# A change to a kernel

A Trainium2 kernel in raw Bass. Each change is traced through the code before it is run; then its result is given, and at the end why.

## The inputs

From the reference program:

~~~python
kernel_name = 'mk_vit_tower_d1_tok_img512_r4_0f24f9'
~~~

The reference program's inputs, by name, type and shape:

~~~text
x: float32 [64, 3, 196, 196]
L0_tok_W: float32 [128, 588]
L0_tok_b: float32 [128]
L0_tok_token: float32 [1, 128]
L0_tok_pos: float32 [197, 128]
L0_attn_Wk: float32 [128, 128]
L0_attn_bk: float32 [128]
L0_attn_Wv: float32 [128, 128]
L0_attn_bv: float32 [128]
L0_attn_Wq: float32 [128, 128]
L0_attn_bq: float32 [128]
L0_attn_Wo: float32 [128, 128]
L0_attn_bo: float32 [128]
L0_ffn_r_w1: float32 [128, 32]
L0_ffn_r_b1: float32 [32]
L0_ffn_r_w2: float32 [32, 3]
L0_ffn_r_b2: float32 [3]
L0_ffn_wq0: float32 [128, 128]
L0_ffn_wk0: float32 [128, 128]
L0_ffn_wv0: float32 [128, 128]
L0_ffn_wo0: float32 [128, 128]
L0_ffn_wq1: float32 [128, 128]
L0_ffn_wk1: float32 [128, 64]
L0_ffn_wv1: float32 [128, 64]
L0_ffn_wo1: float32 [128, 128]
L0_ffn_wq2: float32 [128, 128]
L0_ffn_wk2: float32 [128, 16]
L0_ffn_wv2: float32 [128, 16]
L0_ffn_wo2: float32 [128, 128]
~~~

## The kernel

This version passes the check below. Parts that the changes do not touch are left out, as marked.

~~~python
from contextlib import ExitStack
import concourse.bass as bass
from concourse import mybir
B, C, H, P, D = 64, 3, 196, 14, 128
N = H // P
S = N * N + 1
T = (S + 1) // 2
SP = 2 * T
IN = C * P * P
HEADS, DK = 8, 16
KV = (8, 4, 1)
ROWS = C * P
SHIFTS = 3
STEPS = (P + SHIFTS - 1) // SHIFTS
KROWS = SHIFTS * ROWS
HALVES = 2
LINES = N // HALVES
SPOTS = LINES * N
LR, DECAY, EPS = 0.1, 0.9, 1e-05
RING = 16
BATCH = 4
SPLIT = 4
PAIRS = HEADS // 2
SIDE = SPLIT * DK
CHUNK = 2 * SP
# ... lines 26 to 28 left out
ALU = mybir.AluOpType
ACT = mybir.ActivationFunctionType
AX = mybir.AxisListType
class Image:
    def __init__(self, round_, ring):
        self.round, self.ring = round_, ring
    @property
    def i(self):
        return self.round * RING + self.ring
    def back(self, lag):
        return Image(self.round + (self.ring - lag) // RING, (self.ring - lag) % RING)
    def exists(self):
        return not isinstance(self.round, int) or 0 <= self.i < B
    def has(self, earlier):
        return not isinstance(self.round, int) or self.i >= earlier
    def use(self, places):
        return self.round * (RING // places) + self.ring // places + 1
def run_slots(slot, lag):
    for n in range(B + lag):
        slot(Image(n // RING, n % RING))
def two(ap):
    return ap.rearrange("p (t e) -> p t e", t=2)
def column(of):
    return of.rearrange("(d a) -> d a", a=1)
def keys(kt):
    return T if kt == 0 else S - T
PACKED, GATHERED, PATCHED, TURNED, ADDED, ROUTED = 1, 2, 3, 4, 5, 9
PROJECTED, STACKED, MAXED, TOPPED, MIXING, ENDING, STORED = 10, 11, 12, 13, 14, 15, 16
IMGS, TURNS = 4, 8
HEAD = 3
def tower(nc, ins, out):
    with ExitStack() as ctx:
        sb = lambda name, shape, dt=F32: ctx.enter_context(nc.sbuf_tensor(name, shape, dt))
        sem = lambda name: ctx.enter_context(nc.semaphore(name))
        image = ins["x"]
        ident = sb("ident", [128, 128])
# ... lines 65 to 68 left out
        w_raw = [sb(f"w_raw{c}", [D, D]) for c in "qkv"]
        b_raw = [sb(f"b_raw{c}", [D, 1]) for c in "qkv"]
        w_bias = [sb(f"w_bias{c}", [D, D]) for c in "qkv"]
        w_shift = sb("w_shift", [D, 3])
        wo_attn, w_kq, w_vo = sb("wo_attn", [D, D]), sb("w_kq", [D, D]), sb("w_vo", [D, D])
        steps_i, steps_f = sb("steps_i", [T, 3], I32), sb("steps_f", [T, 3])
        decay, powers = sb("decay", [T, 3]), sb("powers", [T, 3])
        power_wide, causal = sb("power_wide", [T, 2, T]), sb("causal", [T, SP])
# ... lines 77 to 89 left out
        x1t, zt, ut = sb("x1t", [D, SP]), sb("zt", [D, SP]), sb("ut", [D, SP])
# ... lines 91 to 97 left out
        h1 = [sb(f"h1_{j}", [T, 2, D]) for j in range(RING)]
# ... lines 99 to 121 left out
        ps = ctx.enter_context(nc.psum_tensor("ps", [128, 8, 512], F32))
        M0, E0, CX, CY, CZ, CW = 0, 2, 4, 5, 6, 7
        w_rows_in, tok_in, attn_in, ffn_in = sem("w_rows_in"), sem("tok_in"), sem("attn_in"), sem("ffn_in")
        pool_step, dve_step, pe_step, dve_inner = sem("pool_step"), sem("dve_step"), sem("pe_step"), sem("dve_inner")
# ... lines 126 to 128 left out
        img_padded, pads_ready, x_pads_ready, half_ready = (
            sem(x) for x in ("img_padded", "pads_ready", "x_pads_ready", "half_ready"))
        picks_ready, halves_set, ones_set, sets_built, w1_ready = (
            sem(x) for x in ("picks_ready", "halves_set", "ones_set", "sets_built", "w1_ready"))
# ... lines 133 to 141 left out
        u_done, u_ready, out_done, h1_ready = (sem(x) for x in ("u_done", "u_ready", "out_done", "h1_ready"))
# ... lines 143 to 154 left out
        top_turned, top_ready = sem("top_turned"), sem("top_ready")
# ... lines 156 to 158 left out
        IMG_DMAS, GATHER_DMAS, STACK_DMAS = 16 * C, 16 * SHIFTS, 16 * SPLIT
        block = ctx.enter_context(nc.Block())
        def batch_of(b):
            return b.round * (RING // BATCH) + b.ring // BATCH + 1
        @block.sync
        def _(sp):
            sp.dma_start(w_rows[:, :], ins["L0_tok_W"]).then_inc(w_rows_in, 16)
            sp.wait_ge(img_padded, 2)
            def gather(b):
                sp.wait_ge(packed_ready, b.i + 1)
                if b.has(2):
                    sp.wait_ge(patches_done, b.i - 1)
                for g in range(SHIFTS):
                    steps = min(STEPS, P - g * STEPS)
                    sp.dma_start(cols[b.ring % 2][g::SHIFTS, :, 0:steps, :],
                                 packed[b.ring % 2][:, g * STEPS:g * STEPS + steps, :]).then_inc(gathered[b.ring % 2], 16)
            def stack_up(b):
                sp.wait_ge(lo_ready, b.i + 1)
                if b.has(4):
                    sp.wait_ge(e_done, 8 * b.i - 24)
                for s, (q_half, k_half) in enumerate(((0, 2), (0, 3), (1, 2), (1, 3))):
                    sp.dma_start(stack[b.ring % 4][s:2 * SIDE:SPLIT, :, :, :].bitcast(F32),
                                 qk[b.ring % 2][:, q_half:k_half + 1:k_half - q_half, :].bitcast(F32)
                                 ).then_inc(stacked[b.ring % 4], 16)
            def store(b):
                sp.wait_ge(h2_ready, b.i + 1)
                for t in range(2):
                    sp.dma_start(out[bass.ds(b.i, 1), t * T:t * T + keys(t), :].rearrange("a s e -> (a s) e"),
                                 h1[b.ring][0:keys(t), t, :]).then_inc(stored[b.ring], 16)
            def load(b):
                if b.has(IMGS):
                    sp.wait_ge(packed_ready, b.i - IMGS + 1)
                for c in range(C):
                    sp.dma_start(img[b.ring % IMGS][c * P * HALVES:(c + 1) * P * HALVES, :],
                                 image[b.i, c, :, :].rearrange("(i p) w -> p i w", p=P)).then_inc(img_in[b.ring % IMGS], 16)
            def ffn_weights(i):
                set_of = sets[:, i * 4 * D:(i + 1) * 4 * D].rearrange("p (w e) -> p w e", w=4)
                sp.dma_start(raw[i][0][:, :], ins[f"L0_ffn_wq{i}"]).then_inc(ffn_in, 16)
                sp.dma_start(raw[i][1][:, :], ins[f"L0_ffn_wk{i}"]).then_inc(ffn_in, 16)
                v_to = set_of[:, 2, :] if KV[i] == HEADS else raw[i][2][:, :]
                sp.dma_start(v_to, ins[f"L0_ffn_wv{i}"]).then_inc(ffn_in, 16)
                sp.dma_start(set_of[:, 3, :], ins[f"L0_ffn_wo{i}"]).then_inc(ffn_in, 16)
            def routing_weights():
                for to, name in ((r_w1, "r_w1"), (r_w2, "r_w2")):
                    sp.dma_start(to[:, :], ins[f"L0_ffn_{name}"]).then_inc(ffn_in, 16)
                sp.dma_start(r_b1[:, :], column(ins["L0_ffn_r_b1"])).then_inc(ffn_in, 16)
                sp.dma_start(r_b2[:, :], ins["L0_ffn_r_b2"].rearrange("(a k) -> a k", a=1)).then_inc(ffn_in, 16)
            def slot(n):
                plan = [(gather, n.back(GATHERED)), (stack_up, n.back(STACKED)), (store, n.back(STORED)), (load, n)]
                for step, b in plan:
                    if b.exists():
                        step(b)
                if 2 <= n.i < 2 + len(KV):
                    ffn_weights(n.i - 2)
                if n.i == 2 + len(KV):
                    routing_weights()
            run_slots(slot, STORED)
            for j in range(RING):
                sp.wait_ge(stored[j], 32 * B // RING)
        @block.gpsimd
        def _(pool):
            nc.gpsimd.memset(ident[:, :], 0.0).then_inc(pool_step, 1)
            nc.gpsimd.iota(steps_i[:, 0:2], pattern=[[T, 2]], base=0, channel_multiplier=1).then_inc(pool_step, 1)
            nc.gpsimd.iota(steps_i[:, 2:3], pattern=[[0, 1]], base=-1, channel_multiplier=-1).then_inc(pool_step, 1)
# ... lines 223 to 258 left out
            def weights_of(b):
                which = pool.value_load(choice[0:1, b.ring:b.ring + 1], min_val=0, max_val=len(KV) - 1)
                return pool.snap(which * 4 * D)
# ... lines 262 to 275 left out
            def copy_v(b):
                first_column = weights_of(b)
                if b.has(2):
                    pool.wait_ge(v_done, b.i - 1)
                if b.has(4):
                    pool.wait_ge(fin_done, b.i - 3)
                nc.gpsimd.tensor_copy(wv_in[b.ring % 2][:, :],
                                      sets[:, bass.ds(first_column + 2 * D, D)]).then_inc(wv_copied, 1)
                nc.gpsimd.tensor_copy(wo_in[b.ring % 4][:, :],
                                      sets[:, bass.ds(first_column + 3 * D, D)]).then_inc(wo_copied, 1)
            def spread2(b):
                pool.wait_ge(mv2_done, b.i + 1)
                nc.gpsimd.tensor_tensor(var2[:, :], mv2[:, :, 1], eps[:, :], ALU.add).then_inc(var2_done, 1)
                pool.wait_ge(var2_done, b.i + 1)
                if b.has(1):
                    pool.wait_ge(norm2_done, b.i)
                nc.gpsimd.tensor_tensor(rstd2[:, :], var2[:, :], half[:, :], ALU.pow).then_inc(rstd2_done, 1)
                if b.i + ADDED >= MAXED:
                    normalise2(b)
            def normalise2(b):
                pool.wait_ge(rstd2_done, b.i + 1)
                pool.wait_ge(turned2, b.i)
                for t in range(2):
                    last = nc.gpsimd.tensor_scalar(xhat2[:, t, :], h1[b.ring][:, t, :], mv2[:, t, 0:1], rstd2[:, t:t + 1],
                                                   ALU.subtract, ALU.mult)
                last.then_inc(norm2_done, 1)
# ... lines 302 to 318 left out
            def keep_h0(b):
                pool.wait_ge(attn_in, 16 * 9)
                pool.wait_ge(h0_ready, b.i + 1)
                if b.has(RING):
                    pool.wait_ge(stored[b.ring], 32 * b.round)
                nc.gpsimd.tensor_tensor(h1[b.ring][:, :, :], two(h0[:, :]), bo_rows[:, :, :], ALU.add).then_inc(kept, 1)
            def slot(n):
                plan = [(copy_qk, n.back(PROJECTED)), (copy_v, n.back(TOPPED)), (spread2, n.back(ADDED)),
                        (normalise1, n.back(PATCHED)), (keep_h0, n.back(PATCHED))]
                for step, b in plan:
                    if b.exists():
                        step(b)
                if ROUTED - len(KV) <= n.i < ROUTED:
                    build_set(n.i - ROUTED + len(KV))
            run_slots(slot, TOPPED)
        @block.tensor
        def _(pe):
            pe.wait_ge(pool_step, 6)
            pe.wait_ge(dve_step, 1)
            for s in range(STEPS):
                last = nc.tensor.transpose(ps[:, s, 0:D], w_perm[:, s, :], ident[:, :])
            last.then_inc(pe_step, 1)
            pe.wait_ge(attn_in, 16 * 9)
            for k in range(3):
                last = nc.tensor.transpose(ps[:, CY, k * D:(k + 1) * D], w_raw[k][:, :], ident[:, :])
            last.then_inc(pe_step, 1)
            pe.wait_ge(dve_step, 2)
            for t in range(2):
                last = nc.tensor.matmul(ps[0:T, CZ, t * T:(t + 1) * T], power_wide[:, t, :], ident[0:T, 0:T],
                                        start=True, stop=True)
            last.then_inc(pe_step, 1)
            pe.wait_ge(dve_step, 3)
            nc.tensor.matmul(ps[:, CW, 0:D], w_bias[1][:, :], w_bias[0][:, :], start=True, stop=True)
            nc.tensor.matmul(ps[:, CW, D:2 * D], w_bias[2][:, :], wo_attn[:, :], start=True, stop=True).then_inc(pe_step, 1)
            pe.wait_ge(pads_ready, 1)
            pe.wait_ge(picks_ready, 1)
            pe.wait_ge(w_tok_ready, 1)
            def patches(b, first=0, end=STEPS):
                if first == 0:
                    wait_patches(b)
                for s in range(first, end):
                    last = nc.tensor.matmul(ps[:, CY, 0:N * N], w_tok[0:KROWS, s, :], cols[b.ring % 2][:, :, s, :],
                                            start=(s == 0), stop=(s == STEPS - 1))
                if end == STEPS:
                    last.then_inc(patches_done, 1)
            def wait_patches(b):
                pe.wait_ge(gathered[b.ring % 2], GATHER_DMAS * b.use(2))
                if b.has(1):
                    pe.wait_ge(h0t_ready, b.i)
                last_out, last_qk = b.back(ENDING + 1 - PATCHED), b.back(PROJECTED + 1 - PATCHED)
                if last_out.exists():
                    pe.wait_ge(h2_ready, last_out.i + 1)
                elif last_qk.exists():
                    pe.wait_ge(lo_ready, last_qk.i + 1)
            def turn_patches(b):
                pe.wait_ge(h0t_ready, b.i + 1)
                added = b.back(ADDED - PATCHED)
                if added.exists():
                    pe.wait_ge(h1_ready, added.i + 1)
                elif b.has(1):
                    pe.wait_ge(h0_ready, b.i)
                for t in range(2):
                    last = nc.tensor.transpose(ps[0:T, CZ, t * D:(t + 1) * D], h0t[:, t * T:(t + 1) * T], ident[:, :])
                last.then_inc(rows_done, 1)
            def turn_normed1(b):
                pe.wait_ge(norm1_done, b.i + 1)
                last_top, routed = b.back(TOPPED + 1 - TURNED), b.back(ROUTED + 1 - TURNED)
                if routed.exists() and routed.ring % BATCH == 0:
                    pe.wait_ge(log_ready, batch_of(routed))
                elif last_top.exists():
                    pe.wait_ge(top_ready, last_top.i + 1)
                elif b.has(1):
                    pe.wait_ge(z_ready, b.i)
# ... lines 392 to 396 left out
            def project_z(b):
                pe.wait_ge(x1t_ready, b.i + 1)
                nc.tensor.matmul(ps[:, CX, 0:SP], w_kq[:, :], x1t[:, :], start=True, stop=True).then_inc(z_done, 1)
            def scores(b):
                pe.wait_ge(z_ready, b.i + 1)
                ended, added = b.back(ENDING - TURNED), b.back(ADDED + 1 - TURNED)
                if ended.exists():
                    pe.wait_ge(mixed_t_ready, ended.i + 1)
                elif added.exists():
                    pe.wait_ge(x2t_ready, added.i + 1)
                nc.tensor.matmul(ps[0:T, CW, 0:SP], zt[:, 0:T], x1t[:, :], start=True, stop=True)
                nc.tensor.matmul(ps[0:T, CW, SP:SP + T], zt[:, T:SP], x1t[:, T:SP],
                                 start=True, stop=True).then_inc(scores_done, 1)
            def weigh(b):
                pe.wait_ge(att_ready, b.i + 1)
                topped, patched = b.back(TOPPED - TURNED), b.back(PATCHED - TURNED)
                if topped.exists():
                    pe.wait_ge(v_ready, topped.i + 1)
                elif patched.exists():
                    pe.wait_ge(h0_ready, patched.i + 1)
                xhat = xhat1[b.ring % 2]
                nc.tensor.matmul(ps[:, CZ, 0:SP], xhat[:, 0, :], att[:, 0:SP], start=True, stop=False)
                nc.tensor.matmul(ps[:, CZ, T:SP], xhat[:, 1, :], att[:, SP:SP + T],
                                 start=False, stop=True).then_inc(u_done, 1)
            def attend_out(b):
                pe.wait_ge(u_ready, b.i + 1)
                for t in range(2):
                    last = nc.tensor.matmul(ps[0:T, CZ, t * D:(t + 1) * D], ut[:, t * T:(t + 1) * T], w_vo[:, :],
                                            start=True, stop=True)
                last.then_inc(out_done, 1)
            def turn_normed2(b):
                pe.wait_ge(norm2_done, b.i + 1)
                turned, ended = b.back(TURNED - ADDED), b.back(ENDING - ADDED)
                if turned.exists():
                    pe.wait_ge(att_ready, turned.i + 1)
                elif ended.exists():
                    pe.wait_ge(mixed_t_ready, ended.i + 1)
                for t in range(2):
                    last = nc.tensor.transpose(ps[:, CW, t * T:(t + 1) * T], xhat2[:, t, :], ident[0:T, 0:T])
                last.then_inc(turned2, 1)
            def route_hidden(b):
                pe.wait_ge(x2t_ready, b.i + BATCH)
                turned, topped = b.back(TURNED - ROUTED), b.back(TOPPED - ROUTED)
                if topped.exists():
                    pe.wait_ge(top_ready, topped.i + 1)
                elif turned.exists():
                    pe.wait_ge(z_ready, turned.i + 1)
                if not b.has(BATCH):
                    pe.wait_ge(w1_ready, 1)
                    pe.wait_ge(ffn_in, 16 * 16)
                nc.tensor.matmul(ps[0:D // 4, CX, 0:BATCH], r_w1_mean[:, :], sums[:, b.ring % TURNS:b.ring % TURNS + BATCH],
                                 start=True, stop=True).then_inc(hid_done, 1)
            def route_logits(b):
                pe.wait_ge(hid_ready, batch_of(b))
                for j in range(BATCH):
                    last = nc.tensor.matmul(ps[0:1, CX, j * len(KV):(j + 1) * len(KV)], hidden[:, j:j + 1], r_w2[:, :],
                                            start=True, stop=True)
                last.then_inc(log_done, 1)
            def project_qk(b):
                pe.wait_ge(w_copied, b.i + 1)
                patched, last_out = b.back(PATCHED - PROJECTED), b.back(ENDING + 1 - PROJECTED)
                if patched.exists():
                    pe.wait_ge(h0t_ready, patched.i + 1)
                elif last_out.exists():
                    pe.wait_ge(h2_ready, last_out.i + 1)
                nc.tensor.matmul(ps[:, CY, 0:SP], w_in[b.ring % 2][:, 0, :], x2t[b.ring % TURNS][:, :], start=True, stop=True)
                nc.tensor.matmul(ps[:, CY, SP:2 * SP], w_in[b.ring % 2][:, 1, :], x2t[b.ring % TURNS][:, :],
                                 start=True, stop=True).then_inc(qk_done, 1)
            def project_v(b):
# ... lines 466 to 469 left out
                elif added.exists():
                    pe.wait_ge(h1_ready, added.i + 1)
                elif b.has(1):
                    pe.wait_ge(v_ready, b.i)
# ... lines 474 to 476 left out
                last.then_inc(v_done, 1)
            def max_scores(b, k):
                if k == 0:
                    pe.wait_ge(stacked[b.ring % 4], STACK_DMAS * b.use(4))
                if b.has(1) or k >= 1:
                    pe.wait_ge(m_read, 8 * b.i + 2 * k)
                qt, m = k // 2, k % 2
                for j in range(2):
                    for side in range(2):
                        rows = slice(side * SIDE, (side + 1) * SIDE)
                        last = nc.tensor.matmul(ps[0:T, M0 + side, j * SP:(j + 1) * SP],
                                                stack[b.ring % 4][rows, 2 * m + j, 0, qt * T:(qt + 1) * T],
                                                stack[b.ring % 4][rows, 2 * m + j, 1, :], start=True, stop=True)
                        if j == 1:
                            last.then_inc(m_done, 1)
            def turn_top(b):
                pe.wait_ge(split_done, b.i + 1)
                routed, turned = b.back(ROUTED + 1 - TOPPED), b.back(TURNED - TOPPED)
                if turned.exists():
                    pe.wait_ge(z_ready, turned.i + 1)
                elif routed.exists() and routed.ring % BATCH == 0:
                    pe.wait_ge(log_ready, batch_of(routed))
                elif b.has(1):
                    pe.wait_ge(top_ready, b.i)
                for t in range(2):
                    last = nc.tensor.transpose(ps[:, CX, t * T:(t + 1) * T], top_halves[:, t, :], ident[0:T, 0:T])
                last.then_inc(top_turned, 1)
            def key_scores(b, k):
                if k == 0:
                    pe.wait_ge(top_ready, b.i + 1)
                if b.has(1) or k >= 1:
                    pe.wait_ge(exp_done, 8 * b.i + 2 * k)
# ... lines 509 to 539 left out
            def row_mix(b):
                pe.wait_ge(mix_ready, b.i + 1)
                for t in range(2):
                    for g in range(2):
                        at = (2 * t + g) * D
                        last = nc.tensor.transpose(ps[0:T, CW, at:at + D], mix[:, g, t * T:(t + 1) * T], ident[:, :])
                last.then_inc(mix_rowed, 1)
            def turn_mixed(b):
                pe.wait_ge(mixed_ready, b.i + 1)
                for t in range(2):
                    last = nc.tensor.transpose(ps[:, CW, t * T:(t + 1) * T], mixed[:, t, :], ident[0:T, 0:T])
                last.then_inc(mixed_turned, 1)
            def project_out(b):
                pe.wait_ge(mixed_t_ready, b.i + 1)
                pe.wait_ge(wo_copied, b.i + 1)
                projected = b.back(PROJECTED - ENDING)
                if projected.exists():
                    pe.wait_ge(lo_ready, projected.i + 1)
                elif b.has(1):
                    pe.wait_ge(h2_ready, b.i)
                for t in range(2):
                    last = nc.tensor.matmul(ps[0:T, CY, t * D:(t + 1) * D], mixed_t[:, t * T:(t + 1) * T],
                                            wo_in[b.ring % 4][:, :], start=True, stop=True)
                last.then_inc(fin_done, 1)
            def slot(n):
                patched, turned, added = n.back(PATCHED), n.back(TURNED), n.back(ADDED)
                projected, maxed, topped = n.back(PROJECTED), n.back(MAXED), n.back(TOPPED)
                mixing, ending = n.back(MIXING), n.back(ENDING)
                arriving = n.back(PATCHED - 1) if n.i < PROJECTED else Image(-1, 0)
                routing = n.back(ROUTED) if n.back(ROUTED).ring % BATCH == 0 else Image(-1, 0)
                plan = [
                    (mix_values, ending, 0), (mix_values, ending, 1), (key_scores, mixing, 0),
                    (max_scores, maxed, 0), (turn_normed1, turned), (attend_out, added), (row_mix, ending),
                    (project_z, turned), (patches, patched), (turn_mixed, ending), (max_scores, maxed, 1),
                    (key_scores, mixing, 1), (turn_top, topped), (scores, turned), (turn_patches, patched),
                    (max_scores, maxed, 2), (key_scores, mixing, 2), (project_qk, projected),
                    (route_hidden, routing), (project_v, topped), (max_scores, maxed, 3), (key_scores, mixing, 3),
                    (turn_normed2, added), (route_logits, routing), (weigh, turned), (project_out, ending),
                ]
                filling = [
                    (patches, patched, HEAD if n.i <= PROJECTED else 0, STEPS), (attend_out, added),
                    (turn_normed1, turned), (turn_patches, patched), (project_z, turned), (route_hidden, routing),
                    (scores, turned), (patches, arriving, 0, HEAD), (route_logits, routing),
                    (project_qk, projected), (weigh, turned), (turn_normed2, added),
                ]
                for step, b, *which in filling if n.i < MAXED else plan:
                    if b.exists():
                        step(b, *which)
            run_slots(slot, ENDING)
        @block.vector
        def _(dve):
            for j in range(2):
                nc.vector.memset(cols[j][:, :, STEPS - 1, :], 0.0).then_inc(img_padded, 1)
            nc.vector.memset(w_perm[:, :, :], 0.0).then_inc(dve_inner, 1)
            dve.wait_ge(dve_inner, 1)
            dve.wait_ge(w_rows_in, 16)
            for g in range(SHIFTS):
                for s in range(STEPS):
                    if g * STEPS + s < P:
                        src = w_rows[:, :].rearrange("h (r j) -> h r j", j=P)[:, :, g * STEPS + s]
                        last = nc.vector.tensor_copy(w_perm[:, s, g:KROWS:SHIFTS], src)
            last.then_inc(dve_step, 1)
            dve.wait_ge(pool_step, 9)
            nc.vector.tensor_copy(power_wide[:, :, :], powers[:, 0:2].unsqueeze(2).to_broadcast([T, 2, T])).then_inc(dve_step, 1)
            nc.vector.tensor_tensor(picks[:, 0, :], ident[:, 0:PAIRS], ident[:, HEADS:HEADS + PAIRS], ALU.add)
            nc.vector.tensor_tensor(picks[:, 1, :], ident[:, SIDE + PAIRS:SIDE + HEADS],
# ... lines 606 to 622 left out
            dve.wait_ge(dve_inner, 2)
            nc.vector.tensor_tensor(add_rows[:, 0, :], pos_rows[:, 0, :], plus_rows[:, 0, :], ALU.add)
            nc.vector.tensor_tensor(add_rows[0:S - T, 1, :], pos_rows[0:S - T, 1, :], plus_rows[0:S - T, 1, :],
                                    ALU.add).then_inc(add_ready, 1)
            dve.wait_ge(pe_step, 2)
            for k in range(3):
                last = nc.vector.tensor_reduce(w_shift[:, k:k + 1], ps[:, CY, k * D:(k + 1) * D], AX.X, ALU.add)
            last.then_inc(dve_inner, 1)
            dve.wait_ge(dve_inner, 3)
            for k in range(3):
                last = nc.vector.tensor_scalar(w_shift[:, k:k + 1], w_shift[:, k:k + 1], b_raw[k][:, :], 1.0 / D,
                                               ALU.subtract, ALU.mult)
            last.then_inc(dve_inner, 1)
            dve.wait_ge(dve_inner, 4)
            for k in range(3):
                last = nc.vector.tensor_scalar(w_bias[k][:, :], ps[:, CY, k * D:(k + 1) * D], w_shift[:, k:k + 1], None,
                                               ALU.subtract)
            last.then_inc(dve_step, 1)
            dve.wait_ge(pe_step, 3)
            nc.vector.scalar_tensor_tensor(mask[:, 0:SP], ps[0:T, CZ, 0:SP], powers[:, 2:3], causal[:, :], ALU.mult, ALU.mult)
            nc.vector.scalar_tensor_tensor(mask[:, SP:SP + T], ps[0:T, CZ, 0:T], powers[:, 2:3], causal[:, 0:T],
                                           ALU.mult, ALU.mult).then_inc(mask_ready, 1)
# ... lines 645 to 647 left out
            dve.wait_ge(halves_set, 1)
            nc.vector.memset(w_shift[:, 0:1], 0.0).then_inc(pads_ready, 1)
            def tokens(b):
                dve.wait_ge(rows_done, b.i + 1)
                if b.has(1):
                    dve.wait_ge(kept, b.i)
                    dve.wait_ge(norm1_done, b.i)
                nc.vector.tensor_tensor(two(h0[:, :]), two(ps[0:T, CZ, 0:2 * D]), add_rows[:, :, :],
                                        ALU.add).then_inc(h0_ready, 1)
            def measure(b):
# ... lines 658 to 665 left out
                if b.i == 4:
                    dve.wait_ge(ffn_in, 16 * 16)
                    nc.vector.tensor_scalar(r_w1_mean[:, :], r_w1[:, :], 1.0 / S, None, ALU.mult).then_inc(w1_ready, 1)
            def mask_scores(b):
                dve.wait_ge(scores_done, b.i + 1)
                if b.has(1):
                    dve.wait_ge(u_done, b.i)
                nc.vector.tensor_tensor(att[:, :], ps[0:T, CW, 0:SP + T], mask[:, :], ALU.mult).then_inc(att_ready, 1)
            def add_attention(b):
                dve.wait_ge(out_done, b.i + 1)
                dve.wait_ge(kept, b.i + 1)
                nc.vector.tensor_tensor(h1[b.ring][:, :, :], two(ps[0:T, CZ, 0:2 * D]), h1[b.ring][:, :, :], ALU.add).then_inc(h1_ready, 1)
                dve.wait_ge(add_ready, 1)
                dve.wait_ge(h1_ready, b.i + 1)
                for t in range(2):
                    last = nc.vector.bn_stats(stats2[:, t, :], h1[b.ring][:, t, :])
                last.then_inc(stats2_done, 1)
                dve.wait_ge(add_ready, 1)
                dve.wait_ge(stats2_done, b.i + 1)
                for t in range(2):
                    last = nc.vector.bn_aggr(mv2[:, t, :], stats2[:, t, :])
                last.then_inc(mv2_done, 1)
            def normalise2(b):
                dve.wait_ge(rstd2_done, b.i + 1)
                if b.has(1):
                    dve.wait_ge(turned2, b.i)
                for t in range(2):
                    last = nc.vector.tensor_scalar(xhat2[:, t, :], h1[b.ring][:, t, :],
                                                   mv2[:, t, 0:1], rstd2[:, t:t + 1], ALU.subtract, ALU.mult)
                last.then_inc(norm2_done, 1)
            def route_relu(b):
                dve.wait_ge(hid_done, batch_of(b))
                if b.has(BATCH):
                    dve.wait_ge(log_done, batch_of(b) - 1)
                nc.vector.tensor_scalar(hidden[:, :], ps[0:D // 4, CX, 0:BATCH], r_b1[:, :], 0.0,
                                        ALU.add, ALU.max).then_inc(hid_ready, 1)
# ... lines 702 to 730 left out
            def maximum(b, c):
                dve.wait_ge(m_done, 8 * b.i + c + 1)
                if c == 0 and b.has(1):
                    dve.wait_ge(split_done, b.i)
                columns = ps[0:T, M0 + c % 2, 0:CHUNK].rearrange("p (h s) -> p h s", h=2)[:, :, 0:S]
                first = PAIRS * (c % 2) + 2 * (c // 2 % 2)
                nc.vector.tensor_reduce(top[:, c // 4, first:first + 2], columns, AX.X, ALU.max,
                                        negate=True).then_inc(m_read, 1)
            def low_halves(b):
                dve.wait_ge(hi_ready, b.i + 1)
                nc.vector.tensor_tensor(qk[b.ring % 2][:, 1::2, :], two(ps[:, CY, 0:2 * SP]),
                                        qk[b.ring % 2][:, 0::2, :].bitcast(F32), ALU.subtract).then_inc(lo_ready, 1)
            def split_top(b):
                dve.wait_ge(m_read, 8 * b.i + 8)
                if b.has(1):
                    dve.wait_ge(top_turned, b.i)
                sides = top_halves[:, :, :].rearrange("p t (a c) -> p t a c", a=2)
                tops = top[:, :, :].unsqueeze(2).to_broadcast([T, 2, 2, HEADS])
                nc.vector.tensor_copy(sides[:, :, :, 0:HEADS].bitcast(F32R), tops).then_inc(split_hi, 1)
                dve.wait_ge(split_hi, b.i + 1)
                nc.vector.tensor_tensor(sides[:, :, :, HEADS:2 * HEADS], tops, sides[:, :, :, 0:HEADS],
                                        ALU.subtract).then_inc(split_done, 1)
            def normalise(b):
                dve.wait_ge(mix_rowed, b.i + 1)
                view = ps[0:T, CW, :].rearrange("p (x c) -> p x c", c=2 * DK)
                nc.vector.reciprocal(rsum[:, :], view[:, :, DK]).then_inc(rsum_done, 1)
                dve.wait_ge(rsum_done, b.i + 1)
                if b.has(1):
                    dve.wait_ge(mixed_turned, b.i)
                nc.vector.tensor_tensor(mixed[:, :, :].rearrange("p t (x c) -> p (t x) c", c=DK), view[:, :, 0:DK],
                                        rsum[:, :].unsqueeze(2).to_broadcast([T, 16, DK]),
                                        ALU.mult).then_inc(mixed_ready, 1)
            def finish(b):
                dve.wait_ge(fin_done, b.i + 1)
                nc.vector.tensor_tensor(h1[b.ring][:, :, :], two(ps[0:T, CY, 0:2 * D]), h1[b.ring][:, :, :], ALU.add).then_inc(h2_ready, 1)
            def slot(n):
                patched, turned, added = n.back(PATCHED), n.back(TURNED), n.back(ADDED)
                projected, maxed, ending = n.back(PROJECTED), n.back(MAXED), n.back(ENDING)
                routing = n.back(ROUTED) if n.back(ROUTED).ring % BATCH == 0 else Image(-1, 0)
                choosing = n.back(ROUTED + 1) if n.back(ROUTED + 1).ring % BATCH == 0 else Image(-1, 0)
                plan = [
                    (maximum, maxed, 0), (maximum, maxed, 1), (choose, choosing), (normalise, ending),
                    (add_attention, added), (maximum, maxed, 2), (maximum, maxed, 3), (tokens, patched),
                    (mask_scores, turned), (maximum, maxed, 4), (maximum, maxed, 5), (route_relu, routing),
                    (measure, patched), (low_halves, projected), (maximum, maxed, 6), (maximum, maxed, 7),
                    (route_bias, routing), (finish, ending), (split_top, maxed),
                ]
                if n.i < MAXED:
                    plan = [(choose, choosing), (add_attention, added), (tokens, patched), (measure, patched),
                            (mask_scores, turned), (route_relu, routing), (route_bias, routing),
                            (normalise2, added), (low_halves, projected)]
                for step, b, *which in plan:
                    if b.exists():
                        step(b, *which)
            run_slots(slot, ENDING)
        @block.scalar
        def _(act):
            for to, name in ((w_raw[0], "Wq"), (w_raw[1], "Wk"), (w_raw[2], "Wv"), (wo_attn, "Wo")):
                act.dma_start(to[:, :], ins[f"L0_attn_{name}"]).then_inc(attn_in, 16)
            for to, name in zip(b_raw, ("bq", "bk", "bv")):
                act.dma_start(to[:, :], column(ins[f"L0_attn_{name}"])).then_inc(attn_in, 16)
            for t in range(2):
                act.dma_start(bo_rows[:, t, :], ins["L0_attn_bo"].partition_broadcast(T)).then_inc(attn_in, 16)
            act.dma_start(pos_rows[:, 0, :], ins["L0_tok_pos"][0:T, :]).then_inc(tok_in, 16)
            act.dma_start(pos_rows[0:S - T, 1, :], ins["L0_tok_pos"][T:S, :]).then_inc(tok_in, 16)
            act.dma_start(plus_rows[0:1, 0, :], ins["L0_tok_token"]).then_inc(tok_in, 16)
            act.dma_start(plus_rows[1:T, 0, :], ins["L0_tok_b"].partition_broadcast(T - 1)).then_inc(tok_in, 16)
            act.dma_start(plus_rows[0:S - T, 1, :], ins["L0_tok_b"].partition_broadcast(S - T)).then_inc(tok_in, 16)
            def pack(b, part):
                if part == 0:
                    act.wait_ge(img_in[b.ring % IMGS], IMG_DMAS * b.use(IMGS))
                    if b.has(2):
                        act.wait_ge(gathered[b.ring % 2], GATHER_DMAS * b.back(2).use(2))
                first, end = ((0, P // 2), (P // 2, P))[part]
                last = nc.scalar.activation(packed[b.ring % 2][:, first:end, :],
                                            img[b.ring % IMGS][:, :].rearrange("p (x w) -> p w x", w=P)[:, first:end, :],
                                            ACT.Copy)
                if part == 1:
                    last.then_inc(packed_ready, 1)
            first_image = Image(0, 0)
            pack(first_image, 0)
            pack(first_image, 1)
            act.wait_ge(pe_step, 1)
            nc.scalar.activation(w_tok[:, :, :], ps[:, 0:STEPS, 0:D], ACT.Copy).then_inc(w_tok_ready, 1)
            act.wait_ge(pe_step, 4)
            nc.scalar.activation(w_kq[:, :], ps[:, CW, 0:D], ACT.Copy)
            nc.scalar.activation(w_vo[:, :], ps[:, CW, D:2 * D], ACT.Copy).then_inc(w_vo_ready, 1)
            act.wait_ge(x_pads_ready, 1)
            act.wait_ge(ones_set, 1)
            def keep_h0t(b):
                act.wait_ge(patches_done, b.i + 1)
                if b.has(1):
                    act.wait_ge(rows_done, b.i)
                nc.scalar.activation(h0t[:, 1:S], ps[:, CY, 0:N * N], ACT.Copy).then_inc(h0t_ready, 1)
            def keep_x1t(b):
                act.wait_ge(turned1, b.i + 1)
                if b.has(1):
                    act.wait_ge(scores_done, b.i)
                nc.scalar.activation(x1t[:, 0:S], ps[:, CX, 0:S], ACT.Copy).then_inc(x1t_ready, 1)
            def keep_z(b):
                act.wait_ge(z_done, b.i + 1)
                if b.has(1):
                    act.wait_ge(scores_done, b.i)
                nc.scalar.activation(zt[:, :], ps[:, CX, 0:SP], ACT.Copy).then_inc(z_ready, 1)
            def keep_u(b):
                act.wait_ge(u_done, b.i + 1)
                if b.has(1):
                    act.wait_ge(out_done, b.i)
                nc.scalar.activation(ut[:, :], ps[:, CZ, 0:SP], ACT.Copy).then_inc(u_ready, 1)
            def keep_x2t(b):
                act.wait_ge(turned2, b.i + 1)
                if b.has(TURNS):
                    act.wait_ge(v_done, b.i - TURNS + 1)
                nc.scalar.activation(x2t[b.ring % TURNS][:, 0:S], ps[:, CW, 0:S], ACT.Copy,
                                     accum_out=sums[:, b.ring % TURNS:b.ring % TURNS + 1]).then_inc(x2t_ready, 1)
            def route_exp(b):
                act.wait_ge(less_done, batch_of(b))
                nc.scalar.activation(e[:, :, :], less[:, :, :], ACT.Exp).then_inc(e_ready, 1)
            def high_halves(b):
                act.wait_ge(qk_done, b.i + 1)
                if b.has(2):
                    act.wait_ge(stacked[(b.ring - 2) % 4], STACK_DMAS * b.back(2).use(4))
                nc.scalar.activation(qk[b.ring % 2][:, 0::2, :], two(ps[:, CY, 0:2 * SP]), ACT.Copy).then_inc(hi_ready, 1)
            def exponent(b, c):
                act.wait_ge(e_done, 8 * b.i + c + 1)
                if b.has(1):
                    act.wait_ge(pv_done, 2 * b.i - (1 if c < 4 else 0))
                nc.scalar.activation(prob[:, c, :], ps[0:T, E0 + c % 2, 0:CHUNK], ACT.Exp,
                                     scale=DK ** -0.5).then_inc(exp_done, 1)
            def top_row(b):
                act.wait_ge(top_turned, b.i + 1)
                if b.has(2):
                    act.wait_ge(e_done, 8 * b.i - 8)
                nc.scalar.activation(top_rows[b.ring % 2][:, :], ps[:, CX, 0:SP], ACT.Copy).then_inc(top_ready, 1)
            def keep_v(b):
                act.wait_ge(v_done, b.i + 1)
                if b.has(2):
                    act.wait_ge(pv_done, 2 * (b.i - 1))
                nc.scalar.activation(v_ones[b.ring % 2][:, :, :, 0:DK],
                                     ps[0:T, CZ, 0:2 * D].rearrange("p (t h d) -> p t h d", t=2, d=DK),
                                     ACT.Copy).then_inc(v_ready, 1)
            def keep_mix(b):
                act.wait_ge(pv_done, 2 * (b.i + 1))
                if b.has(1):
                    act.wait_ge(mix_rowed, b.i)
                nc.scalar.activation(mix[:, :, :].rearrange("p g s -> p (g s)"), ps[:, CW, 0:2 * SP],
                                     ACT.Copy).then_inc(mix_ready, 1)
            def keep_mixed_t(b):
                act.wait_ge(mixed_turned, b.i + 1)
                if b.has(1):
                    act.wait_ge(fin_done, b.i)
                nc.scalar.activation(mixed_t[:, :], ps[:, CW, 0:SP], ACT.Copy).then_inc(mixed_t_ready, 1)
            def slot(n):
                turned, added, patched = n.back(TURNED), n.back(ADDED), n.back(PATCHED)
                arrived = n.back(PACKED) if n.i > PACKED else Image(-1, 0)
                projected, topped, mixing, ending = n.back(PROJECTED), n.back(TOPPED), n.back(MIXING), n.back(ENDING)
                routing = n.back(ROUTED) if n.back(ROUTED).ring % BATCH == 0 else Image(-1, 0)
                plan = [
                    (keep_mix, ending), (exponent, mixing, 0), (keep_x1t, turned), (exponent, mixing, 1),
                    (keep_z, turned), (pack, arrived, 0), (keep_h0t, patched), (keep_mixed_t, ending),
                    (exponent, mixing, 2), (exponent, mixing, 3), (top_row, topped), (exponent, mixing, 4),
                    (exponent, mixing, 5), (high_halves, projected), (keep_v, topped), (keep_x2t, added),
                    (exponent, mixing, 6), (exponent, mixing, 7), (keep_u, turned), (pack, arrived, 1),
                    (route_exp, routing),
                ]
                if n.i < MAXED:
                    plan = [(keep_h0t, patched), (keep_x1t, turned), (keep_z, turned), (pack, arrived, 0), (pack, arrived, 1),
                            (route_exp, routing), (high_halves, projected), (keep_u, turned), (keep_x2t, added)]
                for step, b, *which in plan:
                    if b.exists():
                        step(b, *which)
            run_slots(slot, ENDING)
def build(nc, ins, out):
    tower(nc, ins, out)
INPUTS = ["x", "L0_tok_W", "L0_tok_b", "L0_tok_token", "L0_tok_pos",
# ... lines 906 to 910 left out
def kernel(**inputs):
# ... lines 912 to 916 left out
    for name in INPUTS:
        a = np.ascontiguousarray(inputs[name])
        arrays[f"in_{name}"] = a
        ins[name] = nc.dram_tensor(f"in_{name}", a.shape, mybir.dt.from_np(a.dtype), kind="ExternalInput").ap()
    out = nc.dram_tensor("out", (B, S, D), F32, kind="ExternalOutput").ap()
# ... lines 922 to 924 left out
~~~

## The check

Each version is built for the chip and then run in the instruction-level simulator with its race detector on. The run must end, and the outputs must be finite and agree with the reference within bounds. A version can fail by a data race, a semaphore race, a deadlock, NaN or inf, wrong values, a read of memory that it has not written, or a refusal by the build. The simulator fills memory that was never written with NaN and refuses most reads of bytes that still belong to an earlier tile.

## Change 1, to the kernel above

~~~diff
--- before.py
+++ after.py
@@ -55,7 +55,8 @@
 PACKED, GATHERED, PATCHED, TURNED, ADDED, ROUTED = 1, 2, 3, 4, 5, 9
 PROJECTED, STACKED, MAXED, TOPPED, MIXING, ENDING, STORED = 10, 11, 12, 13, 14, 15, 16
 IMGS, TURNS = 4, 8
-HEAD = 3
+HEAD, LOADED, FFN = 3, 2, 2
+DRAINED = B + ADDED + 1
 def tower(nc, ins, out):
     with ExitStack() as ctx:
         sb = lambda name, shape, dt=F32: ctx.enter_context(nc.sbuf_tensor(name, shape, dt))
@@ -163,7 +164,6 @@
         @block.sync
         def _(sp):
             sp.dma_start(w_rows[:, :], ins["L0_tok_W"]).then_inc(w_rows_in, 16)
-            sp.wait_ge(img_padded, 2)
             def gather(b):
                 sp.wait_ge(packed_ready, b.i + 1)
                 if b.has(2):
@@ -204,14 +204,17 @@
                 sp.dma_start(r_b1[:, :], column(ins["L0_ffn_r_b1"])).then_inc(ffn_in, 16)
                 sp.dma_start(r_b2[:, :], ins["L0_ffn_r_b2"].rearrange("(a k) -> a k", a=1)).then_inc(ffn_in, 16)
             def slot(n):
-                plan = [(gather, n.back(GATHERED)), (stack_up, n.back(STACKED)), (store, n.back(STORED)), (load, n)]
+                plan = [(gather, n.back(GATHERED)), (stack_up, n.back(STACKED)), (store, n.back(STORED)), (load, n.back(-LOADED))]
                 for step, b in plan:
                     if b.exists():
                         step(b)
-                if 2 <= n.i < 2 + len(KV):
-                    ffn_weights(n.i - 2)
-                if n.i == 2 + len(KV):
+                if FFN <= n.i < FFN + len(KV):
+                    ffn_weights(n.i - FFN)
+                if n.i == FFN + len(KV):
                     routing_weights()
+            for i in range(LOADED):
+                load(Image(0, i))
+            sp.wait_ge(img_padded, 2)
             run_slots(slot, STORED)
             for j in range(RING):
                 sp.wait_ge(stored[j], 32 * B // RING)
@@ -338,21 +341,22 @@
             for s in range(STEPS):
                 last = nc.tensor.transpose(ps[:, s, 0:D], w_perm[:, s, :], ident[:, :])
             last.then_inc(pe_step, 1)
-            pe.wait_ge(attn_in, 16 * 9)
-            for k in range(3):
-                last = nc.tensor.transpose(ps[:, CY, k * D:(k + 1) * D], w_raw[k][:, :], ident[:, :])
-            last.then_inc(pe_step, 1)
-            pe.wait_ge(dve_step, 2)
-            for t in range(2):
-                last = nc.tensor.matmul(ps[0:T, CZ, t * T:(t + 1) * T], power_wide[:, t, :], ident[0:T, 0:T],
-                                        start=True, stop=True)
-            last.then_inc(pe_step, 1)
-            pe.wait_ge(dve_step, 3)
-            nc.tensor.matmul(ps[:, CW, 0:D], w_bias[1][:, :], w_bias[0][:, :], start=True, stop=True)
-            nc.tensor.matmul(ps[:, CW, D:2 * D], w_bias[2][:, :], wo_attn[:, :], start=True, stop=True).then_inc(pe_step, 1)
-            pe.wait_ge(pads_ready, 1)
-            pe.wait_ge(picks_ready, 1)
             pe.wait_ge(w_tok_ready, 1)
+            def fold_weights():
+                pe.wait_ge(attn_in, 16 * 9)
+                for k in range(3):
+                    last = nc.tensor.transpose(ps[:, E0, k * D:(k + 1) * D], w_raw[k][:, :], ident[:, :])
+                last.then_inc(pe_step, 1)
+                pe.wait_ge(dve_step, 2)
+                for t in range(2):
+                    last = nc.tensor.matmul(ps[0:T, CZ, t * T:(t + 1) * T], power_wide[:, t, :], ident[0:T, 0:T],
+                                            start=True, stop=True)
+                last.then_inc(pe_step, 1)
+                pe.wait_ge(dve_step, 3)
+                nc.tensor.matmul(ps[:, CW, 0:D], w_bias[1][:, :], w_bias[0][:, :], start=True, stop=True)
+                nc.tensor.matmul(ps[:, CW, D:2 * D], w_bias[2][:, :], wo_attn[:, :], start=True, stop=True).then_inc(pe_step, 1)
+                pe.wait_ge(pads_ready, 1)
+                pe.wait_ge(picks_ready, 1)
             def patches(b, first=0, end=STEPS):
                 if first == 0:
                     wait_patches(b)
@@ -373,7 +377,9 @@
             def turn_patches(b):
                 pe.wait_ge(h0t_ready, b.i + 1)
                 added = b.back(ADDED - PATCHED)
-                if added.exists():
+                if added.exists() and b.i + PATCHED < MAXED:
+                    pe.wait_ge(u_ready, added.i + 1)
+                elif added.exists():
                     pe.wait_ge(h1_ready, added.i + 1)
                 elif b.has(1):
                     pe.wait_ge(h0_ready, b.i)
@@ -420,8 +426,9 @@
                                  start=False, stop=True).then_inc(u_done, 1)
             def attend_out(b):
                 pe.wait_ge(u_ready, b.i + 1)
-                for t in range(2):
-                    last = nc.tensor.matmul(ps[0:T, CZ, t * D:(t + 1) * D], ut[:, t * T:(t + 1) * T], w_vo[:, :],
+                bank = M0 if b.i + ADDED < MAXED else CZ
+                for t in range(2):
+                    last = nc.tensor.matmul(ps[0:T, bank, t * D:(t + 1) * D], ut[:, t * T:(t + 1) * T], w_vo[:, :],
                                             start=True, stop=True)
                 last.then_inc(out_done, 1)
             def turn_normed2(b):
@@ -438,7 +445,7 @@
                 pe.wait_ge(x2t_ready, b.i + BATCH)
                 turned, topped = b.back(TURNED - ROUTED), b.back(TOPPED - ROUTED)
                 if topped.exists():
-                    pe.wait_ge(top_ready, topped.i + 1)
+                    pe.wait_ge(top_ready, topped.i + (0 if b.i + ROUTED >= DRAINED else 1))
                 elif turned.exists():
                     pe.wait_ge(z_ready, turned.i + 1)
                 if not b.has(BATCH):
@@ -480,6 +487,8 @@
                     pe.wait_ge(stacked[b.ring % 4], STACK_DMAS * b.use(4))
                 if b.has(1) or k >= 1:
                     pe.wait_ge(m_read, 8 * b.i + 2 * k)
+                else:
+                    pe.wait_ge(h1_ready, MAXED - ADDED)
                 qt, m = k // 2, k % 2
                 for j in range(2):
                     for side in range(2):
@@ -491,12 +500,12 @@
                             last.then_inc(m_done, 1)
             def turn_top(b):
                 pe.wait_ge(split_done, b.i + 1)
-                routed, turned = b.back(ROUTED + 1 - TOPPED), b.back(TURNED - TOPPED)
+                routed, turned = b.back(ROUTED - TOPPED), b.back(TURNED - TOPPED)
                 if turned.exists():
                     pe.wait_ge(z_ready, turned.i + 1)
                 elif routed.exists() and routed.ring % BATCH == 0:
                     pe.wait_ge(log_ready, batch_of(routed))
-                elif b.has(1):
+                else:
                     pe.wait_ge(top_ready, b.i)
                 for t in range(2):
                     last = nc.tensor.transpose(ps[:, CX, t * T:(t + 1) * T], top_halves[:, t, :], ident[0:T, 0:T])
@@ -582,9 +591,18 @@
                     (scores, turned), (patches, arriving, 0, HEAD), (route_logits, routing),
                     (project_qk, projected), (weigh, turned), (turn_normed2, added),
                 ]
-                for step, b, *which in filling if n.i < MAXED else plan:
+                draining = [
+                    (mix_values, ending, 0), (key_scores, mixing, 0), (max_scores, maxed, 0), (mix_values, ending, 1),
+                    (key_scores, mixing, 1), (max_scores, maxed, 1), (row_mix, ending), (project_qk, projected),
+                    (route_hidden, routing), (key_scores, mixing, 2), (max_scores, maxed, 2), (turn_mixed, ending),
+                    (route_logits, routing), (turn_top, topped), (project_v, topped), (project_out, ending),
+                    (key_scores, mixing, 3), (max_scores, maxed, 3),
+                ]
+                for step, b, *which in filling if n.i < MAXED else draining if n.i >= DRAINED else plan:
                     if b.exists():
                         step(b, *which)
+                if n.i == PATCHED - 1:
+                    fold_weights()
             run_slots(slot, ENDING)
         @block.vector
         def _(dve):
@@ -626,7 +644,7 @@
                                     ALU.add).then_inc(add_ready, 1)
             dve.wait_ge(pe_step, 2)
             for k in range(3):
-                last = nc.vector.tensor_reduce(w_shift[:, k:k + 1], ps[:, CY, k * D:(k + 1) * D], AX.X, ALU.add)
+                last = nc.vector.tensor_reduce(w_shift[:, k:k + 1], ps[:, E0, k * D:(k + 1) * D], AX.X, ALU.add)
             last.then_inc(dve_inner, 1)
             dve.wait_ge(dve_inner, 3)
             for k in range(3):
@@ -635,7 +653,7 @@
             last.then_inc(dve_inner, 1)
             dve.wait_ge(dve_inner, 4)
             for k in range(3):
-                last = nc.vector.tensor_scalar(w_bias[k][:, :], ps[:, CY, k * D:(k + 1) * D], w_shift[:, k:k + 1], None,
+                last = nc.vector.tensor_scalar(w_bias[k][:, :], ps[:, E0, k * D:(k + 1) * D], w_shift[:, k:k + 1], None,
                                                ALU.subtract)
             last.then_inc(dve_step, 1)
             dve.wait_ge(pe_step, 3)
@@ -674,7 +692,8 @@
             def add_attention(b):
                 dve.wait_ge(out_done, b.i + 1)
                 dve.wait_ge(kept, b.i + 1)
-                nc.vector.tensor_tensor(h1[b.ring][:, :, :], two(ps[0:T, CZ, 0:2 * D]), h1[b.ring][:, :, :], ALU.add).then_inc(h1_ready, 1)
+                bank = M0 if b.i + ADDED < MAXED else CZ
+                nc.vector.tensor_tensor(h1[b.ring][:, :, :], two(ps[0:T, bank, 0:2 * D]), h1[b.ring][:, :, :], ALU.add).then_inc(h1_ready, 1)
                 dve.wait_ge(add_ready, 1)
                 dve.wait_ge(h1_ready, b.i + 1)
                 for t in range(2):
@@ -779,6 +798,11 @@
                     plan = [(choose, choosing), (add_attention, added), (tokens, patched), (measure, patched),
                             (mask_scores, turned), (route_relu, routing), (route_bias, routing),
                             (normalise2, added), (low_halves, projected)]
+                if n.i >= DRAINED:
+                    plan = [(maximum, maxed, 0), (maximum, maxed, 1), (choose, choosing), (maximum, maxed, 2),
+                            (maximum, maxed, 3), (normalise, ending), (route_relu, routing), (low_halves, projected),
+                            (maximum, maxed, 4), (route_bias, routing), (maximum, maxed, 5), (finish, ending),
+                            (maximum, maxed, 6), (maximum, maxed, 7), (split_top, maxed)]
                 for step, b, *which in plan:
                     if b.exists():
                         step(b, *which)
@@ -812,6 +836,8 @@
             pack(first_image, 1)
             act.wait_ge(pe_step, 1)
             nc.scalar.activation(w_tok[:, :, :], ps[:, 0:STEPS, 0:D], ACT.Copy).then_inc(w_tok_ready, 1)
+            pack(Image(0, 1), 0)
+            pack(Image(0, 1), 1)
             act.wait_ge(pe_step, 4)
             nc.scalar.activation(w_kq[:, :], ps[:, CW, 0:D], ACT.Copy)
             nc.scalar.activation(w_vo[:, :], ps[:, CW, D:2 * D], ACT.Copy).then_inc(w_vo_ready, 1)
@@ -882,7 +908,7 @@
                 nc.scalar.activation(mixed_t[:, :], ps[:, CW, 0:SP], ACT.Copy).then_inc(mixed_t_ready, 1)
             def slot(n):
                 turned, added, patched = n.back(TURNED), n.back(ADDED), n.back(PATCHED)
-                arrived = n.back(PACKED) if n.i > PACKED else Image(-1, 0)
+                arrived = n.back(PACKED) if n.i > PACKED + 1 else Image(-1, 0)
                 projected, topped, mixing, ending = n.back(PROJECTED), n.back(TOPPED), n.back(MIXING), n.back(ENDING)
                 routing = n.back(ROUTED) if n.back(ROUTED).ring % BATCH == 0 else Image(-1, 0)
                 plan = [
@@ -896,6 +922,11 @@
                 if n.i < MAXED:
                     plan = [(keep_h0t, patched), (keep_x1t, turned), (keep_z, turned), (pack, arrived, 0), (pack, arrived, 1),
                             (route_exp, routing), (high_halves, projected), (keep_u, turned), (keep_x2t, added)]
+                if n.i >= DRAINED:
+                    plan = [(exponent, mixing, 0), (exponent, mixing, 1), (keep_mix, ending), (exponent, mixing, 2),
+                            (exponent, mixing, 3), (high_halves, projected), (exponent, mixing, 4), (keep_mixed_t, ending),
+                            (route_exp, routing), (top_row, topped), (exponent, mixing, 5), (exponent, mixing, 6),
+                            (exponent, mixing, 7), (keep_v, topped)]
                 for step, b, *which in plan:
                     if b.exists():
                         step(b, *which)
~~~

### Trace

1. Hunks in order.
- Constants: `HEAD, LOADED, FFN = 3, 2, 2`, `DRAINED = B + ADDED + 1` = 64 + 5 + 1 = 70.
- sync: loads run two slots ahead, the `img_padded` wait comes after two early loads, and `FFN` replaces literal 2.
- tensor preamble: the `w_tok_ready` wait moves up. The weight folding becomes `fold_weights`, called after slot 2, with its transposes in bank `E0` (2) instead of `CY` (5).
- `turn_patches`: `u_ready` instead of `h1_ready` while filling.
- `attend_out`, `add_attention`: bank `M0` (0) while filling.
- `route_hidden`: `top_ready` lower by one once slot >= `DRAINED`.
- `max_scores`: the first one waits `h1_ready` >= 7.
- `turn_top`: `routed` is now `b.back(ROUTED - TOPPED)`, and the last branch is `else`.
- New `draining` orders on tensor, vector and scalar.
- vector: `w_shift` and `w_bias` read `E0`.
- scalar: image 1 is packed early; `arrived` starts at slot 3.

2. Early loads. Sync issues `load(0)` and `load(1)`, then slot n issues `load(n+2)`. Can a load overwrite an unpacked `img`? At slot 2, `load(4)` waits `packed_ready` >= 1, so image 0 has been packed. At slot 30, `load(32)` waits 29, so images 0..28 are packed, 28 being the previous holder. At slot 62, image 64 fails `exists()`. The pad memset is to `cols`, and `img_padded` is still waited before the first `gather`. No overwrite is possible.

3. Packing. Scalar packs 0, copies `w_tok`, packs 1, then waits `pe_step` 4. Slot 3 packs image 2, so none is skipped or doubled. `packed[1]` has no earlier reader. Each wait for `img_in[1]` is met by a load already issued without conditions.

4. Could the delayed folding form a startup cycle? PE waits `w_tok_ready` (scalar, after `pe_step` 1), then at slot 2 `patches(0, 0, 3)` waits `gathered[0]` >= 48. That gather needs `packed_ready` 1 and `img_padded` 2, both produced without `pe_step` 2. `fold_weights` then supplies `pe_step` 2, 3, 4. The chain is acyclic in the printed lines.

5. `E0` in the folding: 3 * 128 = 384 fp32 columns fit one 512-column bank. The scalar read of banks 0..4 ended before `w_tok_ready`, and DVE reads the same bank under `pe_step` 2. Patch partial sums stay in bank 5 between slots 2 and 3. The Trainium skill's PSUM page makes a `first_mm` clear only its own bank and quadrants, so folding in banks 2, 6 and 7 leaves them intact. `pads_ready` is waited in `fold_weights`, before `turn_patches(0)` in slot 3 reads the `h0t` pads.

6. `CZ` while filling. Slot 5 runs `turn_patches(2)`: it waits `u_ready` >= 1, so `keep_u(0)` has read the `weigh(0)` result. `weigh(0)` itself waited `h0_ready` >= 2, covering `tokens(1)`. Slot 11, `turn_patches(8)`, waits `u_ready` 7. Slot 12 has 9 + 3 = 12, not below `MAXED`, so `turn_patches(9)` waits `h1_ready` 8, matching `attend_out(7)` in `CZ`. Consistent.

7. `M0` while filling. Does `attend_out(1)` overwrite bank 0 while DVE still reads image 0? It needs `u_ready` 2, thus `u_done` 2, thus `att_ready` 2. DVE issues `mask_scores(1)` after `add_attention(0)`, which contains `dve.wait_ge(h1_ready, b.i + 1)`. The read is complete. `max_scores(0, 0)` at slot 12 waits `h1_ready` >= 12 - 5 = 7, covering images 0..6 of slots 5..11; its bank is then free.

8. `turn_top` needs a run near the end, because `routed` changed from lag -3 to lag -4. At slot n the topped image is n - 13, `turned` is n - 4, and `routed` is now n - 9: the image routed in this same slot, where it was n - 10 before. While n <= 67, `turned.exists()` takes the first branch and `routed` is unused. Slot 13: turned 9, `z_ready` 10. Slot 40: turned 36, `z_ready` 37, from `project_z` earlier in the slot.

9. Slot 68: topped 55, turned 64 does not exist, routed 59 has ring 11, 11 % 4 = 3, so `top_ready` >= 55. That was raised for `turn_top(54)` in slot 67. It passes.

10. Slot 69: topped is 56 = `Image(3, 8)`. `b.back(-9)` is 65, absent. `b.back(-4)` is `Image(3, 12)`, i = 60, which exists, and 12 % 4 = 0. PE therefore executes `pe.wait_ge(log_ready, batch_of(routed))` with 3 * 4 + 12 // 4 + 1 = 16.

11. Is routing of image 60 already issued on PE by then? The order chosen is `draining if n.i >= DRAINED else plan`, and 69 < 70, so `plan`. There `(turn_top, topped)` stands before `(route_hidden, routing)` and `(route_logits, routing)`. `routing` at slot 69 is `n.back(9)` = 60, so its matmuls come later in the same PE stream. The wait demands the result of an instruction queued behind it.

12. Could `log_ready` reach 16 otherwise? Batches start at images 0, 4, ..., 60, which is 16 batches, and image 60's is the sixteenth. The increment is in unseen lines (`route_bias` is left out), but the printed waits use one count per batch: `hid_ready`, `log_done` and `log_ready` all against `batch_of`. `route_relu(60)` needs `hid_done` 16, also issued only by `route_hidden(60)`. Through slot 68 only 15 batches have been routed, so `log_ready` stays 15.

13. A second edge closes the same loop: `route_hidden(60)` has 60 + 9 = 69 < 70, so it waits `top_ready` >= 56 + 1 = 57, the product of `turn_top(56)`. In this slot both sides are written for opposite orders.

14. The draining lists. From slot 70 `routing` would be 61, 62, 63, with rings 13, 14, 15, so `route_hidden` never runs there and its lowered wait is never used. At slot 70 `turn_top(57)` sees routed 61 and its branch waits `top_ready` 57, no longer `log_ready` 16, although route image 60 used `CX` the slot before. Whether another wait covers that read is moot, since slot 70 is not reached. The lists drop only steps whose images are past 63 (`tokens`, `scores`, `add_attention`, `pack`, `keep_x2t`); `choose` for image 60 remains. `mix_values` and `project_v` have waits left out, so nothing is claimed about them.

15. Weighing. The loads, the folding and the fill-phase banks are each ordered by a quoted wait. The slot 69 stall depends on no timing: the tensor queue stops at `log_ready` >= 16, batch 16 is never computed, `copy_qk(60)` lacks its choice, and the other engines run dry. The possible `CX` overlap at slot 70 ranks behind it because PE never gets there. The forecast is a hang near the end of the run.

Verdict before the run: it deadlocks (chance of passing: 3 in 100).

### Result

The version deadlocked.

~~~text
DeadlockException: Deadlock detected!
simulate(): machine quiescent with 36 timeline(s) still parked — deadlock:
  core 0 I-1153: parked on SemWait { wait: SyncWait { sync_type: semaphore, id: 195, ant_name: Some("lo_ready"), wait_mode: sem_ge_imm, wait_value: Some(60), wait_reg: None }, receive_overhead_ns: 0 }
  core 0 I-14069: parked on SemWait { wait: SyncWait { sync_type: semaphore, id: 162, ant_name: Some("log_ready"), wait_mode: sem_ge_imm, wait_value: Some(16), wait_reg: None }, receive_overhead_ns: 29 }
  core 0 I-18660: parked on SemWait { wait: SyncWait { sync_type: semaphore, id: 198, ant_name: Some("m_done"), wait_mode: sem_
~~~

## Trying a fix

Steps 10 to 13 found it: `log_ready` 16 is the tensor wait in `turn_top(56)`, `lo_ready` 60 is sync's `stack_up(59)` starved behind it; the message is cut at `m_done`. `DRAINED` is one slot late: slot 69 needs the `draining` order, where routing comes first.

~~~diff
--- before.py
+++ after.py
@@ -57,5 +57,5 @@
 IMGS, TURNS = 4, 8
 HEAD, LOADED, FFN = 3, 2, 2
-DRAINED = B + ADDED + 1
+DRAINED = B + ADDED
 def tower(nc, ins, out):
     with ExitStack() as ctx:
~~~

With `DRAINED` 69, `route_hidden(60)` waits `top_ready` 56, already raised in slot 68, and both routing matmuls precede `turn_top(56)`. `route_relu` and `route_bias` come early enough on vector. Image 64 does not exist, so the steps dropped at slot 69 had nothing left to do. At slot 70 `top_ready` 57 carries the earlier `log_ready` 16. The risk is the left-out waits of `mix_values` and `project_v` under the new order. Chance of passing: 88 in 100.

The patched version passed the check.

The run shows that slot 69 works as the start for `draining`, and the left-out waits held under it; the patched version was not run on a chip. The patch cures the fault and takes back no part of the change. "both routing matmuls precede `turn_top(56)`" miscounts: `route_hidden` issues one matmul and `route_logits` four, all before it. No run tested the change's other hunks singly.

## Why change 1 failed

The rule comes from the code: an in-order stream cannot get past a wait for a result that depends on work it issues later. In the original, `ROUTED + 1` made `routed` image 59 in slot 69, and image 60 was awaited in slot 70, one slot after its routing. The Trainium skill's page on hangs names unsatisfiable waits as a cause, so a chip would hang as well (not run).

The trace in hindsight. The forecast was right, decided by steps 10 and 11, which hold. Step 13's second edge, `top_ready` 57, is real but lies behind the parked wait, and the printed part of the message does not show it; the patched version turns it into 56. Step 12 leaned on the left-out `route_bias` for the increment, and the message agrees that 16 was not reached. Step 15's `copy_qk(60)` remark also rested on left-out lines. Step 3's last sentence holds for image 1 alone: `load(5)` and the later loads into the same buffer first wait for `packed_ready`. The `CX` doubt of step 14 is closed in the patched version: before `turn_top(56)` PE waits `log_ready` 16, and `turn_top(57)` comes later on the same queue, also behind `top_ready` 57. The passing run found no fault in the fill-phase banks and early loads in the simulator, though it tested all hunks together.

To carry over. When a change reorders steps from some slot on and moves a wait to work of the same slot, find every slot where that wait fires and check that the order in force there issues, before the wait, the work on the same stream that the awaited result needs.
